# A change to a kernel

A Trainium2 kernel in raw Bass. Each change is traced through the code before it is run; then its result is given, and at the end why.

## The inputs

From the reference program:

~~~python
kernel_name = 'mk_cond_resid_d4_seqx_r4_8ca259'
~~~

The reference program's inputs, by name, type and shape:

~~~text
x: float32 [64, 64, 512]
itok_B_0_3: int32 [64]
itok_B_0_6: int32 [64]
itok_B_0_7: int32 [64]
itok_B_1_198: int32 [64]
L0_cond_W_base: float32 [512, 512]
L0_cond_Wt: float32 [512, 512]
L0_cond_A: float32 [4, 16, 512]
L0_cond_B_w: float32 [4, 512, 16]
L0_cond_Wp: float32 [512, 512]
L0_cond_scaling: float32 [4]
L1_cond_W: float32 [512, 512]
L1_cond_A: float32 [8, 16, 512]
L1_cond_Bm: float32 [8, 512, 16]
L1_cond_scalings: float32 [8]
L2_cond_weights: float32 [8, 64, 64]
L3_cond_weights: float32 [200, 64, 64]
~~~

## The kernel

This version passes the check below. Parts that the changes do not touch are left out, as marked.

~~~python
from contextlib import ExitStack
import concourse.bass as bass
from concourse import mybir
ALU = mybir.AluOpType
ACT = mybir.ActivationFunctionType
F32 = mybir.dt.float32
F32R = mybir.dt.float32r
I32 = mybir.dt.int32
PART = 128
BATCH = 64
SEQ = 64
D = 512
RANK = 16
E0 = 4
E1 = 8
E2 = 8
E3 = 200
KC = D // PART
PAIRS = BATCH * SEQ // PART
QUAD = 4
# ... lines 21 to 27 stand in the diff
def wait(eng, sem, value):
    if not isinstance(value, int) or value > 0:
        eng.wait_ge(sem, value)
def build(nc, x, e0_ids, e1_ids, e2_ids, e3_ids, w_base, w_t, a0, b0, w_p, s0, w1, a1, b1, s1, w2, w3, out):
    ctx = ExitStack()
    with ctx:
        def sb(name, shape, dt=F32, of=ctx):
# ... lines 35 to 44 stand in the diff
        g_code = sb("g_code", [1, QUADS], I32)
        lane = sb("lane", [PART, PAIRS], I32)
        lane64 = sb("lane64", [PART, PAIRS], I32)
        w3_rows = sb("w3_rows", [PART, PAIRS], I32)
        first = ExitStack()
        w1_sb = sb("w1_sb", [PART, KC, D], of=first)
# ... lines 51 to 63 stand in the diff
        wt = sb("wt", [PART, 2, KC, D], F32R)
        wb = sb("wb", [PART, 2, KC, D], F32R)
        g1 = sb("g1", [PART, 2, KC, D], F32R)
        a0_sb = sb("a0_sb", [R0, D])
        a1_sb = sb("a1_sb", [PART, D])
        b0_sb = sb("b0_sb", [PART, E0, KC, RANK])
        b1_sb = sb("b1_sb", [PART, E1, KC, RANK])
        s0_sb = sb("s0_sb", [PART, E0])
        s1_sb = sb("s1_sb", [PART, E1])
        w2_sb = sb("w2_sb", [PART, E2 // 2, SEQ])
        b0_by = sb("b0_by", [PART, 2, KC, E0, RANK], F32R)
        b0_now = sb("b0_now", [PART, KC, E0, RANK])
        b1_by = sb("b1_by", [PART, KC, E1, RANK])
        a0T = sb("a0T", [PART, 2, KC, R0], F32R)
# ... lines 78 to 92 stand in the diff
        w2_sel = sb("w2_sel", [PART, QUAD, SEQ])
        w3_now = sb("w3_now", [PART, QUAD, SEQ])
# ... lines 95 to 116 stand in the diff
        b_scaled = sem("b_scaled")
        w3_plus = sem("w3_plus")
        setup_ps = sem("setup_ps")
        setup_act = sem("setup_act")
        setup_dve = sem("setup_dve")
        table_out = sem("table_out")
        iota_set, code_step, code_set, rows_set = sem("iota_set"), sem("code_step"), sem("code_set"), sem("rows_set")
        w2_placed = sem("w2_placed")
        p_done, p_set = sem("p_done"), sem("p_set")
        x_in = [sem(f"x_in{h}") for h in range(2)]
        y_done, yh_set, yl_set = sem("y_done"), sem("yh_set"), sem("yl_set")
        z_rest, z_rest2 = sem("z_rest"), sem("z_rest2")
        u_placed = sem("u_placed")
        z_done, zh_set, zl_set = sem("z_done"), sem("zh_set"), sem("zl_set")
        v_in = [sem(f"v_in{u}") for u in range(QUAD)]
        v_twice = sem("v_twice")
        o_done, o_set = sem("o_done"), sem("o_set")
        o_out = [sem(f"o_out{h}") for h in range(2)]
# ... lines 135 to 152 stand in the diff
        def bank_of(name):
            return bank[ORDER[name]]
# ... lines 155 to 175 stand in the diff
                sp.dma_start(x_raw[:, 2 * h:2 * h + 2, :],
                             x_rows[:, bass.ds(QUAD * i + 2 * h, 2), :]).then_inc(x_in[h], 16)
            def store_last(u):
                sp.wait_ge(o_set, QUAD * (QUADS - 1) + u + 1)
                sp.dma_start(out_rows[:, PAIRS - QUAD + u, :], o_sb[:, u, :]).then_inc(o_out[u // 2], 16)
            def store(i, h):
                sp.wait_ge(o_set, QUAD * i + 2 * h + 2)
                sp.dma_start(out_rows[:, bass.ds(QUAD * i + 2 * h, 2), :],
                             o_sb[:, 2 * h:2 * h + 2, :]).then_inc(o_out[h], 16)
            for h in range(2):
                load(0, h)
            def fetch_v(i, u):
# ... lines 188 to 207 stand in the diff
                fetch_v(0, u)
            def turn(i):
# ... lines 210 to 219 left out
            for h in range(2):
                sp.wait_ge(o_out[h], 16 * (QUADS - 1) + 32)
        @block.gpsimd
        def _(pool):
            nc.gpsimd.memset(ident[:, :], 0.0).then_inc(ones_set, 1)
            nc.gpsimd.iota(lane[:, :], pattern=[[0, PAIRS]], base=0, channel_multiplier=1).then_inc(iota_set, 1)
            nc.gpsimd.memset(owner[:, :], 1.0).then_inc(ones_set, 1)
            pool.wait_ge(ones_set, 2)
            nc.gpsimd.affine_select(out=ident[:, :], in_=ident[:, :], compare_op=ALU.not_equal, fill=1.0,
                                    base=0, pattern=[[-1, PART]], channel_multiplier=1).then_inc(ident_set, 1)
            nc.gpsimd.affine_select(out=owner[:, :], in_=owner[:, :], compare_op=ALU.is_ge, fill=0.0,
                                    base=0, pattern=[[-RANK, E1]], channel_multiplier=1).then_inc(ones_set, 1)
# ... lines 232 to 240 stand in the diff
                        out=w3_all[:, j, :], out_offset=None, in_=w3_flat,
                        in_offset=bass.IndirectOffsetOnAxis(ap=w3_rows[:, j:j + 1], axis=0)
                    ).then_inc(w3_in[min(j // QUAD, 2)], 16)
# ... lines 244 to 266 stand in the diff
                for u in range(QUAD):
# ... lines 268 to 275 left out
        def _(act):
            def read(name, dst, src):
                act.wait_ge(setup_ps, place[name] + 1)
                nc.scalar.activation(dst, src, ACT.Copy).then_inc(setup_act, 1)
            def read_table(name, first_e, heads, src):
                read(name, u_tab[:, 0, :, first_e:first_e + heads, :].rearrange("p k e r -> p k (e r)"),
# ... lines 282 to 322 stand in the diff
                wait(act, o_done, QUAD * i + u - 1)
                nc.scalar.activation(yy[u % 2][:, :, 0, :],
                                     y_ps[u % 2][:, :].rearrange("p (k t) -> p k t", k=KC),
                                     ACT.Copy).then_inc(yh_set, 1)
            def copy_p(i):
                act.wait_ge(p_done, 2 * QUAD * (i + 1))
                wait(act, y_done, QUAD * (i - 1))
                for b in range(2):
                    rows = slice(SEQ * b, SEQ * b + SEQ)
                    nc.scalar.activation(p_mix[rows, bass.ds(p_slot(i), QUAD), rows],
                                         p_ps[rows, 0:QUAD * SEQ].rearrange("p (n d) -> p n d", d=SEQ),
                                         ACT.Copy).then_inc(p_set, 1)
# ... lines 335 to 340 left out
            def copy_out(i, u):
                act.wait_ge(o_done, QUAD * i + u + 1)
                wait(act, o_out[u // 2], 16 * i)
                nc.scalar.activation(o_sb[:, u, :], o_ps[u % 2][:, :], ACT.Copy).then_inc(o_set, 1)
            def step(i, u, last):
                act.wait_ge(z_done, QUAD * i + u + 1)
                wait(act, o_done, QUAD * i + u - 1)
                for b in range(2):
                    rows, toks = slice(ZR // 2 * b, ZR // 2 * b + ZR // 2), slice(SEQ * b, SEQ * b + SEQ)
                    nc.scalar.activation(z[u % 2][rows, toks], z_ps[rows, toks], ACT.Copy).then_inc(zh_set, 1)
                if u == 2 and not last:
                    copy_p(i + 1)
                if not (last and u == QUAD - 1):
                    high_y(i, u + 1)
# ... lines 355 to 365 stand in the diff
                step(0, u, False)
# ... lines 367 to 372 left out
        def _(dve):
# ... lines 374 to 380 left out
            for b in range(2):
                half = slice(SEQ * b, SEQ * b + SEQ)
                link(nc.vector.tensor_scalar(lane64[half, :], lane[half, :], float(-SEQ * b), None, ALU.add))
                last = nc.vector.scalar_tensor_tensor(
# ... lines 385 to 389 left out
            def scale(n, b_in, b_sb, b_by, s_sb):
                dve.wait_ge(b_in, 32)
                nc.vector.tensor_tensor(b_by[:, :, :, :].rearrange("p s e r -> p e s r"), b_sb[:, :, :, :],
                                        s_sb[:, :].unsqueeze(2).unsqueeze(3).to_broadcast([PART, n, KC, RANK]),
                                        ALU.mult).then_inc(b_scaled, 1)
            def read(name, dst, src, in1, op):
                dve.wait_ge(setup_ps, place[name] + 1)
                nc.vector.tensor_tensor(dst, src, in1, op).then_inc(setup_dve, 1)
            def low(dst, src, high, ready):
                dve.wait_ge(setup_act, ACT_DONE[ready])
                nc.vector.tensor_tensor(dst, src, high.bitcast(F32), ALU.subtract).then_inc(setup_dve, 1)
            def read_low(name, dst, src, high):
                dve.wait_ge(setup_act, ACT_DONE[name])
                read(name, dst, src, high.bitcast(F32), ALU.subtract)
# ... lines 404 to 441 stand in the diff
            ef = code_part[:, 0, :].rearrange("p (j b) -> p b j", b=2)
            link(nc.vector.scalar_tensor_tensor(out=ef_code[:, :], in0=ef[:, 1], scalar=float(E0 * E1),
                                                in1=ef[:, 0], op0=ALU.mult, op1=ALU.add))
            src, step_of = ids[0:1, 2, :], float(E2)
            for to in (code_part[:, 1, 0:BATCH // 2], code_part[:, 2, 0:BATCH // 4], g_code[:, :]):
                two = src.rearrange("p (j b) -> p b j", b=2)
                last = nc.vector.scalar_tensor_tensor(out=to, in0=two[:, 1], scalar=step_of, in1=two[:, 0],
                                                      op0=ALU.mult, op1=ALU.add)
                src, step_of = to, step_of * step_of
# ... lines 451 to 466 stand in the diff
                wait(dve, o_done, QUAD * i + u - 1)
                nc.vector.tensor_tensor(yy[u % 2][:, :, 1, :], y_ps[u % 2][:, :].rearrange("p (k t) -> p k t", k=KC),
                                        yy[u % 2][:, :, 0, :].bitcast(F32), ALU.subtract).then_inc(yl_set, 1)
            def low_z(i, u):
                half = ZR // 2
                for b in range(2):
                    rows, toks = slice(half * b, half * b + half), slice(SEQ * b, SEQ * b + SEQ)
                    nc.vector.tensor_tensor(z_part[ZR + half * b:ZR + half * (b + 1), 0, toks], z_ps[rows, toks],
                                            z[u % 2][rows, toks].bitcast(F32), ALU.subtract).then_inc(z_rest, 1)
# ... lines 476 to 506 left out
            def turn(i, last=False):
                for u in range(QUAD):
                    dve.wait_ge(zh_set, 2 * (QUAD * i + u + 1))
                    low_z(i, u)
                    if not (last and u == QUAD - 1):
                        low_y(i, u + 1)
                    if u == 0 and not last:
                        add_w3(i + 1)
# ... lines 515 to 531 stand in the diff
                turn(i)
            turn(QUADS - 1, last=True)
        @block.tensor
        def _(pe):
            def free_bank(name):
                last = None
                for before in list(ORDER)[:place[name]]:
                    if ORDER[before] == ORDER[name]:
                        last = before
                if last in ACT_DONE:
                    pe.wait_ge(setup_act, ACT_DONE[last])
                if last in DVE_DONE:
                    pe.wait_ge(setup_dve, DVE_DONE[last])
            def mm(dst, lhsT, rhs, start, stop):
                return nc.tensor.matmul(dst, lhsT, rhs, start=start, stop=stop)
            def product(dst, lhsT, rhs, chunks=KC):
                for k in range(chunks):
                    for a, b in ((0, 0), (0, 1), (1, 0)):
                        last = mm(dst, lhsT(a, k), rhs(b, k), k == 0 and a == b == 0, k == chunks - 1 and a == 1)
                return last
            def flip(name, src, chunks, rows=PART):
                for k in range(chunks):
# ... lines 554 to 598 stand in the diff
                last = nc.tensor.transpose(bank_of("w2T")[0:SEQ, PART * n:PART * n + PART],
                                           w2_sb[:, n, :], ident[:, :])
            last.then_inc(setup_ps, 1)
# ... lines 602 to 638 stand in the diff
                wait(pe, p_set, 2 * i)
            def token_mix(i):
                for u in range(QUAD):
                    for b in range(2):
                        rows = slice(SEQ * b, SEQ * b + SEQ)
                        mm(p_ps[rows, SEQ * u:SEQ * u + SEQ], w2_sel[rows, u, :], w3_now[rows, u, :],
                           True, True).then_inc(p_done, 1)
            def mix(i, u):
# ... lines 647 to 651 left out
                for k in range(KC):
                    cols = slice(PART * k, PART * k + PART)
                    last = mm(y_ps[u % 2][:, cols], x_raw[:, u, cols],
                              p_mix[:, bass.ds(p_slot(i) + u, 1), :].rearrange("p a d -> p (a d)"), True, True)
                last.then_inc(y_done, 1)
            def step(i, u, last):
# ... lines 658 to 672 left out
                for k in range(KC):
                    mm(o_ps[n][:, :], yy[n][:, k, 0, :], g01[:, 0, k, :], k == 0, False)
                    mm(o_ps[n][:, :], yy[n][:, k, 0, :], g01[:, 1, k, :], False, False)
                    mm(o_ps[n][:, :], yy[n][:, k, 1, :], g01[:, 0, k, :], False, False)
                pe.wait_ge(zl_set, 2 * (QUAD * i + u + 1))
# ... lines 678 to 688 stand in the diff
                step(0, u, False)
# ... lines 690 to 712 left out
~~~

## The check

Each version is built for the chip and then run in the instruction-level simulator with its race detector on. The run must end, and the outputs must be finite and agree with the reference within bounds. A version can fail by a data race, a semaphore race, a deadlock, NaN or inf, wrong values, a read of memory that it has not written, or a refusal by the build. The simulator fills memory that was never written with NaN and refuses most reads of bytes that still belong to an earlier tile.

## Change 1, to the kernel above

~~~diff
--- before.py
+++ after.py
@@ -21,7 +21,7 @@
 QUADS = PAIRS // QUAD
 R0 = E0 * RANK
 R1 = E1 * RANK
-T0_ROWS = E1 * R0
+EF = E0 * E1
 ZR = 4 * RANK
 def p_slot(i):
     return QUAD * (i & 1)
@@ -35,10 +35,12 @@
             return of.enter_context(nc.sbuf_tensor(name, shape, dt))
         def sem(name):
             return ctx.enter_context(nc.semaphore(name))
-        v_table = nc.dram_tensor("v_table", [T0_ROWS + R1, 2 * D], F32, kind="Internal").ap()
+        v_table = nc.dram_tensor("v_table", [R0 + R1, 2 * D], F32, kind="Internal").ap()
         ident = sb("ident", [PART, PART])
         ident2 = sb("ident2", [PART, SEQ])
+        fold = sb("fold", [PART, R0], F32R)
         owner = sb("owner", [PART, E1])
+        owner0 = sb("owner0", [PART, E0])
         ids = sb("ids", [PART, 4, BATCH], I32)
         code_part = sb("code_part", [1, 3, BATCH], I32)
         ef_code = sb("ef_code", [1, PAIRS], I32)
@@ -51,13 +53,14 @@
         wp_sb = sb("wp_sb", [PART, KC, D], of=first)
         first.close()
         g01 = sb("g01", [PART, 2, KC, D], F32R)
-        wb_sb = sb("wb_sb", [PART, KC, D])
-        wt_sb = sb("wt_sb", [PART, KC, D])
+        second = ExitStack()
+        wb_sb = sb("wb_sb", [PART, KC, D], of=second)
+        wt_sb = sb("wt_sb", [PART, KC, D], of=second)
+        second.close()
         u_sel = [sb(f"u_sel{n}", [PART, KC, 2, ZR], F32R) for n in range(2)]
+        v_sel = [sb(f"v_sel{u}", [PART, 2, D], F32R) for u in range(QUAD)]
         third = ExitStack()
         wpT = sb("wpT", [PART, 2, KC, D], F32R, of=third)
-        third.close()
-        t0_parts = sb("t0_parts", [PART, E1 // 2, 2, D], F32R, of=third)
         third.close()
         o_sb = sb("o_sb", [PART, QUAD, D])
         yy = [sb(f"yy{n}", [PART, KC, 2, PART], F32R) for n in range(2)]
@@ -78,15 +81,16 @@
         a1T = sb("a1T", [PART, 2, KC, R1], F32R)
         v0 = sb("v0", [R0, D])
         v0T = sb("v0T", [PART, 2, KC, 2, R0], F32R)
-        u0T = sb("u0T", [R0, D])
+        u0T = sb("u0T", [PART, D], F32R)
         gu1T = sb("gu1T", [PART, D])
+        gu1 = sb("gu1", [PART, KC, E1, RANK])
         v1 = sb("v1", [PART, D])
         v1_parts = sb("v1_parts", [PART, 2, D], F32R)
-        cross_all = sb("cross_all", [PART, E1, R0])
-        cross = sb("cross", [PART, 2, E1, R0], F32R)
-        v0g1 = sb("v0g1", [PART, D])
-        t0_sum = sb("t0_sum", [PART, 2, D])
-        u_tab = sb("u_tab", [PART, 2, KC, E0 + E1, RANK], F32R)
+        cross_all = sb("cross_all", [PART, E1, E0, RANK])
+        cross = sb("cross", [PART, 2, EF * RANK], F32R)
+        v0g1_parts = sb("v0g1_parts", [R0, 2, D], F32R)
+        up_sum = sb("up_sum", [PART, 2, EF * RANK])
+        u_tab = sb("u_tab", [PART, 2, KC, E0 + EF, RANK], F32R)
         w2T = sb("w2T", [PART, E2, SEQ])
         w3_all = sb("w3_all", [PART, PAIRS, SEQ])
         p_mix = sb("p_mix", [PART, 2 * QUAD, PART])
@@ -95,22 +99,24 @@
         x_raw = sb("x_raw", [PART, QUAD, D])
         z = [sb(f"z{n}", [PART, PART], F32R) for n in range(2)]
         z_part = sb("z_part", [PART, 2, PART])
-        v_sel = [sb(f"v_sel{u}", [PART, 2, D], F32R) for u in range(QUAD)]
         y_ps = [ctx.enter_context(nc.psum_tensor(f"y_ps{n}", [PART, D], F32)) for n in range(2)]
-        spare_ps = [ctx.enter_context(nc.psum_tensor(f"spare_ps{n}", [PART, D], F32)) for n in range(2)]
         o_ps = [ctx.enter_context(nc.psum_tensor(f"o_ps{n}", [PART, D], F32)) for n in range(2)]
         z_ps = ctx.enter_context(nc.psum_tensor("z_ps", [PART, D], F32))
         p_ps = ctx.enter_context(nc.psum_tensor("p_ps", [PART, D], F32))
-        bank = [y_ps[0][:, :], spare_ps[0][:, :], y_ps[1][:, :], spare_ps[1][:, :],
-                o_ps[0][:, :], o_ps[1][:, :], z_ps[:, :], p_ps[:, :]]
+        spare_ps = [ctx.enter_context(nc.psum_tensor(f"spare_ps{n}", [PART, D], F32)) for n in range(2)]
+        bank = [y_ps[0][:, :], p_ps[:, :], y_ps[1][:, :], spare_ps[0][:, :],
+                o_ps[0][:, :], o_ps[1][:, :], z_ps[:, :], spare_ps[1][:, :]]
         ones_set = sem("ones_set")
         ident_set = sem("ident_set")
         ident2_set = sem("ident2_set")
         zero_set = sem("zero_set")
         ids_in, e3_in = sem("ids_in"), sem("e3_in")
-        a1_in, w1_in, wb_in = sem("a1_in"), sem("w1_in"), sem("wb_in")
+        a1_in = sem("a1_in")
+        w1_in = [sem(f"w1_in{k}") for k in range(KC)]
+        wb_in = [sem(f"wb_in{k}") for k in range(KC)]
         a0_in, wt_in = sem("a0_in"), sem("wt_in")
-        wp_in = [sem(f"wp_in{h}") for h in range(2)]
+        wp_in = sem("wp_in")
+        wt_split = sem("wt_split")
         b0_in, b1_in, w2_in = sem("b0_in"), sem("b1_in"), sem("w2_in")
         w3_in = [sem(f"w3_in{n}") for n in range(3)]
         w1_plus, wb_plus = sem("w1_plus"), sem("wb_plus")
@@ -135,18 +141,19 @@
         x_rows = x.rearrange("(n b) s d -> n (b s) d", b=2).rearrange("n p d -> p n d")
         out_rows = out.rearrange("(n b) s d -> n (b s) d", b=2).rearrange("n p d -> p n d")
         w3_flat = w3.rearrange("e c d -> (e c) d")
-        ORDER = {"wpT_0": 0, "wpT_1": 1, "wpT_2": 2, "wpT_3": 3, "v0": 4, "a1T": 1, "g1_0": 5, "v0T": 2,
-                 "g1_1": 6, "g1_2": 7, "g1_3": 0, "cross": 3, "w2T": 2, "a0T": 4, "v1": 0, "v0g1": 6, "gu1T": 7,
-                 "g01_0": 1, "t0_0": 2, "t0_1": 3, "t0_2": 4, "t0_3": 5, "gu1": 6, "u0T": 7,
-                 "g01_1": 0, "u0": 1, "g01_2": 2, "g01_3": 3}
-        ACT_STEPS = ["wpT_0", "b0_high", "wpT_1", "wpT_2", "wpT_3", "v0", "a1T", "g1_0", "v0T", "g1_1",
-                     "g1_2", "g1_3", "wb_high_0", "wb_high_1", "a0T", "cross_high", "v1", "v1_high",
-                     "wt_high", "v0g1", "gu1T", "g01_0", "t0_0_high", "t0_1_high", "t0_2_high", "t0_3_high",
-                     "gu1", "u0T", "g01_1", "u0", "g01_2", "g01_3"]
-        DVE_STEPS = ["wpT_0", "wpT_1", "wpT_2", "wpT_3", "b0_low", "a1T", "v0T", "g1_0", "g1_1",
-                     "g1_2", "g1_3", "wb_low_0", "wb_low_1", "cross", "cross_low", "w2T_0", "w2T", "v1_low", "a0T",
-                     "wt_low", "g01_0", "t0_0", "t0_1", "t0_0_low", "t0_2", "t0_1_low", "t0_3", "t0_2_low",
-                     "t0_3_low", "gu1", "g01_1", "u0", "g01_2", "g01_3"]
+        ORDER = {"g1_0": 0, "a1T": 1, "g1_1": 2, "wpT_0": 3, "wpT_1": 0, "wpT_2": 1, "wpT_3": 2,
+                 "v0": 3, "g1_2": 0, "g1_3": 1, "w2T": 2, "a0T": 3, "v0T": 0, "v1": 2, "gu1T": 1, "cross": 3,
+                 "v0g1": 2, "u0T": 0, "gu1": 3, "u0": 1, "up_0": 0, "up_1": 2, "up_2": 3, "up_3": 1,
+                 "g01_0": 6, "g01_1": 4, "g01_2": 5, "g01_3": 7}
+        ACT_STEPS = ["g1_0", "wb_high_0", "a1T", "g1_1", "wb_high_1", "b0_high",
+                     "wpT_0", "wpT_1", "wpT_2", "wpT_3", "wb_high_2", "wb_high_3", "wt_high", "v0", "g1_2", "g1_3",
+                     "a0T", "v0T", "v1", "v1_high", "gu1T", "cross_high", "v0g1", "u0T", "gu1", "u0",
+                     "up_0", "up_1", "up_2", "up_3", "g01_0", "g01_1", "g01_2", "g01_3"]
+        DVE_STEPS = ["g1_0", "wb_low_0", "a1T", "g1_1", "wb_low_1", "b0_low",
+                     "wpT_0", "wpT_1", "wpT_2", "wpT_3", "wb_low_2", "wb_low_3", "g1_2", "g1_3", "w2T_0", "w2T",
+                     "a0T", "v0T", "v1_low", "cross", "cross_low", "v0g1", "u0T", "u0",
+                     "up_sum_0", "up_sum_1", "up_0", "up_sum_2", "up_1", "up_sum_3", "up_2", "up_3",
+                     "g01_0", "g01_1", "g01_2", "g01_3"]
         ACT_DONE = {name: n + 1 for n, name in enumerate(ACT_STEPS)}
         DVE_DONE = {name: n + 1 for n, name in enumerate(DVE_STEPS)}
         place = {name: n for n, name in enumerate(ORDER)}
@@ -155,21 +162,20 @@
         block = ctx.enter_context(nc.Block())
         @block.sync
         def _(sp):
-            wp_rows = w_p.rearrange("(c p) d -> p c d", p=PART)
-            sp.dma_start(wp_sb[:, 0:2, :], wp_rows[:, 0:2, :]).then_inc(wp_in[0], 16)
-            sp.dma_start(ids[:, 3, :], e3_ids.partition_broadcast(PART)).then_inc(e3_in, 16)
-            sp.dma_start(wp_sb[:, 2:4, :], wp_rows[:, 2:4, :]).then_inc(wp_in[1], 16)
-            sp.dma_start(b0_sb[:, :, :, :], b0.rearrange("e (p s) r -> p e s r", s=KC)).then_inc(b0_in, 16)
-            sp.dma_start(s0_sb[:, :], s0.partition_broadcast(PART)).then_inc(b0_in, 16)
-            sp.dma_start(w1_sb[:, :, :], w1.rearrange("(c p) d -> p c d", p=PART)).then_inc(w1_in, 16)
-            for n, t in enumerate((e0_ids, e1_ids, e2_ids)):
-                sp.dma_start(ids[:, n, :], t.partition_broadcast(PART)).then_inc(ids_in, 16)
-            sp.dma_start(a1_sb[:, :], a1.rearrange("f r d -> (f r) d")).then_inc(a1_in, 16)
-            sp.dma_start(wb_sb[:, :, :], w_base.rearrange("(c p) d -> p c d", p=PART)).then_inc(wb_in, 16)
-            sp.dma_start(b1_sb[:, :, :, :], b1.rearrange("e (p s) r -> p e s r", s=KC)).then_inc(b1_in, 16)
-            sp.dma_start(s1_sb[:, :], s1.partition_broadcast(PART)).then_inc(b1_in, 16)
-            sp.dma_start(a0_sb[:, :], a0.rearrange("e r d -> (e r) d")).then_inc(a0_in, 16)
-            sp.dma_start(w2_sb[:, :, :], w2.rearrange("(n g) c d -> (g c) n d", g=2)).then_inc(w2_in, 16)
+            w1_rows = w1.rearrange("(c p) d -> p c d", p=PART)
+            wb_rows = w_base.rearrange("(c p) d -> p c d", p=PART)
+            def load_w1(k):
+                cols = slice(PART * k, PART * k + PART)
+                sp.dma_start(w1_sb[:, :, cols], w1_rows[:, :, cols]).then_inc(w1_in[k], 16)
+            def load_wb(k):
+                sp.dma_start(wb_sb[:, k, :], wb_rows[:, k, :]).then_inc(wb_in[k], 16)
+            for k in range(2):
+                load_w1(k)
+                load_wb(k)
+            sp.dma_start(wp_sb[:, :, :], w_p.rearrange("(c p) d -> p c d", p=PART)).then_inc(wp_in, 16)
+            for k in range(2, KC):
+                load_w1(k)
+                load_wb(k)
             sp.dma_start(wt_sb[:, :, :], w_t.rearrange("(c p) d -> p c d", p=PART)).then_inc(wt_in, 16)
             def load(i, h):
                 wait(sp, y_done, QUAD * (i - 1) + 2 * h + 2)
@@ -188,20 +194,19 @@
                 wait(sp, o_done, QUAD * (i - 1) + u + 1)
                 code = sp.value_load(ef_code[0:1, bass.ds(QUAD * i + u, 1)], min_val=0, max_val=(E0 * E1) ** 2 - 1)
                 for b in range(2):
-                    ef = (code >> (5 * b)) & (E0 * E1 - 1)
+                    e = (code >> (5 * b)) & (E0 - 1)
                     f = (code >> (5 * b + 2)) & (E1 - 1)
-                    for part, row in ((0, ef * RANK), (1, f * RANK + T0_ROWS)):
+                    for part, row in ((0, e * RANK), (1, f * RANK + R0)):
                         to = 32 * b + 16 * part
                         sp.dma_start(v_sel[u][to:to + RANK, :, :].rearrange("p h d -> p (h d)").bitcast(F32),
                                      v_table[bass.ds(row, RANK), :]).then_inc(v_in[u], 16)
             sp.wait_ge(setup_dve, DVE_DONE["v1_low"])
-            sp.dma_start(v_table[T0_ROWS:, :],
+            sp.dma_start(v_table[R0:, :],
                          v1_parts[:, :, :].rearrange("p h d -> p (h d)").bitcast(F32)).then_inc(table_out, 16)
-            for n in range(E1 // 2):
-                sp.wait_ge(setup_dve, DVE_DONE[f"t0_{n}_low"])
-                sp.dma_start(v_table[PART * n:PART * n + PART, :],
-                             t0_parts[:, n, :, :].rearrange("p h d -> p (h d)").bitcast(F32)).then_inc(table_out, 16)
-            sp.wait_ge(table_out, 16 * (1 + E1 // 2))
+            sp.wait_ge(setup_dve, DVE_DONE["v0g1"])
+            sp.dma_start(v_table[0:R0, :],
+                         v0g1_parts[:, :, :].rearrange("p h d -> p (h d)").bitcast(F32)).then_inc(table_out, 16)
+            sp.wait_ge(table_out, 32)
             sp.wait_ge(zero_set, 3 + QUAD)
             sp.wait_ge(code_set, 1)
             for u in range(QUAD):
@@ -232,9 +237,6 @@
             pool.wait_ge(ones_set, 3)
             nc.gpsimd.affine_select(out=owner[:, :], in_=owner[:, :], compare_op=ALU.is_ge, fill=0.0,
                                     base=RANK - 1, pattern=[[RANK, E1]], channel_multiplier=-1).then_inc(ident_set, 1)
-            for t in z:
-                nc.gpsimd.memset(t[:, :].bitcast(F32), 0.0).then_inc(zero_set, 1)
-            nc.gpsimd.memset(p_mix[:, :, :], 0.0).then_inc(zero_set, 1)
             def gather_w3(pairs):
                 for j in pairs:
                     pool.indirect_dma_start(
@@ -244,23 +246,37 @@
             def place_u(i, u):
                 code = pool.value_load(ef_code[0:1, bass.ds(QUAD * i + u, 1)], min_val=0, max_val=(E0 * E1) ** 2 - 1)
                 for b in range(2):
-                    for part, e in ((0, (code >> (5 * b)) & (E0 - 1)), (1, ((code >> (5 * b + 2)) & (E1 - 1)) + E0)):
+                    for part, e in ((0, (code >> (5 * b)) & (E0 - 1)), (1, ((code >> (5 * b)) & (EF - 1)) + E0)):
                         col = 32 * b + 16 * part
                         nc.gpsimd.tensor_copy(
                             u_sel[u % 2][:, :, :, col:col + RANK],
                             u_tab[:, :, :, bass.ds(e, 1), :].rearrange("p h k a r -> p k h (a r)")
                         ).then_inc(u_placed, 1)
+            def add_identity(k):
+                pool.wait_ge(w1_in[k], 16)
+                blk = w1_sb[:, k, PART * k:PART * k + PART]
+                nc.gpsimd.tensor_tensor(blk, blk, ident[:, :], ALU.add).then_inc(w1_plus, 1)
+                pool.wait_ge(wb_in[k], 16)
+                blk = wb_sb[:, k, PART * k:PART * k + PART]
+                nc.gpsimd.tensor_tensor(blk, blk, ident[:, :], ALU.add).then_inc(wb_plus, 1)
+            for k in range(2):
+                add_identity(k)
+            for t in z:
+                nc.gpsimd.memset(t[:, :].bitcast(F32), 0.0).then_inc(zero_set, 1)
+            nc.gpsimd.memset(p_mix[:, :, :], 0.0).then_inc(zero_set, 1)
+            for k in range(2, KC):
+                add_identity(k)
             pool.wait_ge(rows_set, 1)
             gather_w3(range(0, QUAD))
-            pool.wait_ge(wb_in, 16)
-            for k in range(KC):
-                blk = wb_sb[:, k, PART * k:PART * k + PART]
-                nc.gpsimd.tensor_tensor(blk, blk, ident[:, :], ALU.add).then_inc(wb_plus, 1)
+            pool.wait_ge(setup_act, ACT_DONE["wt_high"])
+            nc.gpsimd.tensor_tensor(wt[:, 1, :, :], wt_sb[:, :, :], wt[:, 0, :, :].bitcast(F32),
+                                    ALU.subtract).then_inc(wt_split, 1)
+            gather_w3(range(QUAD, 2 * QUAD))
+            pool.wait_ge(wt_split, 1)
             for t in v_sel:
                 nc.gpsimd.memset(t[:, 1, :].bitcast(F32), 0.0).then_inc(zero_set, 1)
-            gather_w3(range(QUAD, 2 * QUAD))
             pool.wait_ge(code_set, 1)
-            pool.wait_ge(setup_dve, DVE_DONE["u0"])
+            pool.wait_ge(setup_dve, DVE_DONE["up_3"])
             for u in range(2):
                 place_u(0, u)
             for i in range(QUADS):
@@ -282,41 +298,51 @@
                      src.rearrange("p (k r) -> p k r", k=KC))
             def high(dst, src):
                 nc.scalar.activation(dst, src, ACT.Copy).then_inc(setup_act, 1)
+            sc = nc.scalar
+            sc.dma_start(ids[:, 3, :], e3_ids.partition_broadcast(PART)).then_inc(e3_in, 16)
+            sc.dma_start(a1_sb[:, :], a1.rearrange("f r d -> (f r) d")).then_inc(a1_in, 16)
+            sc.dma_start(b0_sb[:, :, :, :], b0.rearrange("e (p s) r -> p e s r", s=KC)).then_inc(b0_in, 16)
+            sc.dma_start(s0_sb[:, :], s0.partition_broadcast(PART)).then_inc(b0_in, 16)
+            for n, t in enumerate((e0_ids, e1_ids, e2_ids)):
+                sc.dma_start(ids[:, n, :], t.partition_broadcast(PART)).then_inc(ids_in, 16)
+            sc.dma_start(w2_sb[:, :, :], w2.rearrange("(n g) c d -> (g c) n d", g=2)).then_inc(w2_in, 16)
+            sc.dma_start(a0_sb[:, :], a0.rearrange("e r d -> (e r) d")).then_inc(a0_in, 16)
+            sc.dma_start(b1_sb[:, :, :, :], b1.rearrange("e (p s) r -> p e s r", s=KC)).then_inc(b1_in, 16)
+            sc.dma_start(s1_sb[:, :], s1.partition_broadcast(PART)).then_inc(b1_in, 16)
+            def high_wb(k):
+                act.wait_ge(wb_plus, k + 1)
+                high(wb[:, 0, k, :], wb_sb[:, k, :])
+            def read_g1(k):
+                read(f"g1_{k}", g1[:, 0, k, :], bank_of(f"g1_{k}"))
+            read_g1(0)
+            high_wb(0)
+            read("a1T", a1T[:, 0, :, :].rearrange("p k r -> p (k r)"), bank_of("a1T"))
+            read_g1(1)
+            high_wb(1)
+            act.wait_ge(b_scaled, 1)
+            high(b0_by[:, 0, :, :, :], b0_now[:, :, :, :])
             for s in range(KC):
                 read(f"wpT_{s}", wpT[:, 0, s, :], bank_of(f"wpT_{s}"))
-                if s == 0:
-                    act.wait_ge(b_scaled, 1)
-                    high(b0_by[:, 0, :, :, :], b0_now[:, :, :, :])
+            high_wb(2)
+            high_wb(3)
+            act.wait_ge(wt_in, 16)
+            high(wt[:, 0, :, :], wt_sb[:, :, :])
             read("v0", v0[:, :], bank_of("v0")[0:R0, :])
-            read("a1T", a1T[:, 0, :, :].rearrange("p k r -> p (k r)"), bank_of("a1T"))
-            for k in range(KC):
-                read(f"g1_{k}", g1[:, 0, k, :], bank_of(f"g1_{k}"))
-                if k == 0:
-                    read("v0T", v0T[:, 0, :, :, :], bank_of("v0T")[:, 0:KC * R0].rearrange("p (k r) -> p k r", k=KC)
-                         .unsqueeze(2).to_broadcast([PART, KC, 2, R0]))
-            act.wait_ge(wb_plus, KC)
-            for h in range(2):
-                high(wb[:, 0, 2 * h:2 * h + 2, :], wb_sb[:, 2 * h:2 * h + 2, :])
+            read_g1(2)
+            read_g1(3)
             read("a0T", a0T[:, 0, :, :].rearrange("p k r -> p (k r)"), bank_of("a0T")[:, 0:KC * R0])
-            act.wait_ge(setup_dve, DVE_DONE["cross"])
-            high(cross[:, 0, :, :], cross_all[:, :, :])
+            read("v0T", v0T[:, 0, :, :, :], bank_of("v0T")[:, 0:KC * R0].rearrange("p (k r) -> p k r", k=KC)
+                 .unsqueeze(2).to_broadcast([PART, KC, 2, R0]))
             read("v1", v1[:, :].rearrange("p (n s) -> p s n", s=KC),
                  bank_of("v1").rearrange("p (s n) -> p s n", s=KC))
             act.wait_ge(setup_act, ACT_DONE["v1"])
             high(v1_parts[:, 0, :], v1[:, :])
-            act.wait_ge(wt_in, 16)
-            high(wt[:, 0, :, :], wt_sb[:, :, :])
-            read("v0g1", v0g1[:, :], bank_of("v0g1"))
             read("gu1T", gu1T[:, :], bank_of("gu1T"))
-            read("g01_0", g01[:, 0, 0, :], bank_of("g01_0"))
-            for n in range(E1 // 2):
-                act.wait_ge(setup_dve, DVE_DONE[f"t0_{n}"])
-                high(t0_parts[:, n, 0, :], t0_sum[:, n % 2, :])
-            read_table("gu1", E0, E1, bank_of("gu1"))
-            read("u0T", u0T[:, :], bank_of("u0T")[0:R0, :])
-            read("g01_1", g01[:, 0, 1, :], bank_of("g01_1"))
-            read_table("u0", 0, E0, bank_of("u0")[:, 0:KC * R0])
-            read("g01_2", g01[:, 0, 2, :], bank_of("g01_2"))
+            act.wait_ge(setup_dve, DVE_DONE["cross"])
+            high(cross[:, 0, :], cross_all[:, :, :, :].rearrange("p f e r -> p (f e r)"))
+            read("v0g1", v0g1_parts[:, 0, :], bank_of("v0g1")[0:R0, :])
+            read("u0T", u0T[0:R0, :], bank_of("u0T")[0:R0, :])
+            read("gu1", gu1[:, :, :, :].rearrange("p k f r -> p (k f r)"), bank_of("gu1"))
             def high_y(i, u):
                 i, u = i + u // QUAD, u % QUAD
                 act.wait_ge(y_done, QUAD * i + u + 1)
@@ -355,11 +381,15 @@
                 if not (last and u == QUAD - 1):
                     double_v(i, u + 1)
                 copy_out(i, u)
+            act.wait_ge(zero_set, 3)
+            copy_p(0)
+            read_table("u0", 0, E0, bank_of("u0")[:, 0:KC * R0])
+            for k in range(KC):
+                act.wait_ge(setup_dve, DVE_DONE[f"up_sum_{k}"])
+                high(u_tab[:, 0, k, E0:, :].rearrange("p e r -> p (e r)"), up_sum[:, k % 2, :])
+            for t in range(KC):
+                read(f"g01_{t}", g01[:, 0, t, :], bank_of(f"g01_{t}"))
             act.wait_ge(zero_set, 3 + QUAD)
-            act.wait_ge(setup_dve, DVE_DONE["wt_low"])
-            copy_p(0)
-            read("g01_3", g01[:, 0, 3, :], bank_of("g01_3"))
-            act.wait_ge(table_out, 16 * (1 + E1 // 2))
             high_y(0, 0)
             double_v(0, 0)
             for u in range(QUAD):
@@ -404,38 +434,39 @@
             def read_low_table(name, first_e, heads, src):
                 now = u_tab[:, :, :, first_e:first_e + heads, :].rearrange("p h k e r -> p h k (e r)")
                 read_low(name, now[:, 1], src.rearrange("p (k r) -> p k r", k=KC), now[:, 0])
+            def low_wb(k):
+                low(wb[:, 1, k, :], wb_sb[:, k, :], wb[:, 0, k, :], f"wb_high_{k}")
+            def low_g1(k):
+                read_low(f"g1_{k}", g1[:, 1, k, :], bank_of(f"g1_{k}"), g1[:, 0, k, :])
             scale(E0, b0_in, b0_sb, b0_now, s0_sb)
+            low_g1(0)
+            low_wb(0)
+            read_low("a1T", a1T[:, 1, :, :].rearrange("p k r -> p (k r)"), bank_of("a1T"),
+                     a1T[:, 0, :, :].rearrange("p k r -> p (k r)"))
+            low_g1(1)
+            low_wb(1)
+            low(b0_by[:, 1, :, :, :], b0_now[:, :, :, :], b0_by[:, 0, :, :, :], "b0_high")
             for s in range(KC):
                 read_low(f"wpT_{s}", wpT[:, 1, s, :], bank_of(f"wpT_{s}"), wpT[:, 0, s, :])
-            low(b0_by[:, 1, :, :, :], b0_now[:, :, :, :], b0_by[:, 0, :, :, :], "b0_high")
             dve.wait_ge(ident_set, 2)
-            dve.wait_ge(w1_in, 16)
-            for k in range(KC):
-                blk = w1_sb[:, k, PART * k:PART * k + PART]
-                nc.vector.tensor_tensor(blk, blk, ident[:, :], ALU.add).then_inc(w1_plus, 1)
             for b in range(2):
                 half = slice(SEQ * b, SEQ * b + SEQ)
                 nc.vector.tensor_copy(ident2[half, :], ident[half, half]).then_inc(ident2_set, 1)
-            read_low("a1T", a1T[:, 1, :, :].rearrange("p k r -> p (k r)"), bank_of("a1T"),
-                     a1T[:, 0, :, :].rearrange("p k r -> p (k r)"))
-            read_low("v0T", v0T[:, 1, :, :, :], bank_of("v0T")[:, 0:KC * R0].rearrange("p (k r) -> p k r", k=KC)
-                     .unsqueeze(2).to_broadcast([PART, KC, 2, R0]), v0T[:, 0, :, :, :])
-            for k in range(KC):
-                read_low(f"g1_{k}", g1[:, 1, k, :], bank_of(f"g1_{k}"), g1[:, 0, k, :])
+                nc.vector.tensor_copy(fold[half, :], ident[half, half]).then_inc(ident2_set, 1)
+            nc.vector.tensor_tensor(owner0[:, :], owner[:, 0:E0], owner[:, E0:], ALU.add).then_inc(ident2_set, 1)
+            low_wb(2)
+            low_wb(3)
             scale(E1, b1_in, b1_sb, b1_by, s1_sb)
-            for h in range(2):
-                low(wb[:, 1, 2 * h:2 * h + 2, :], wb_sb[:, 2 * h:2 * h + 2, :], wb[:, 0, 2 * h:2 * h + 2, :],
-                    f"wb_high_{h}")
-            read("cross", cross_all[:, :, :], bank_of("cross")[:, 0:R0].unsqueeze(1).to_broadcast([PART, E1, R0]),
-                 owner[:, :].unsqueeze(2).to_broadcast([PART, E1, R0]), ALU.mult)
-            low(cross[:, 1, :, :], cross_all[:, :, :], cross[:, 0, :, :], "cross_high")
+            low_g1(2)
+            low_g1(3)
             w2_bank = bank_of("w2T")[0:SEQ, :].rearrange("p (g c) -> p g c", c=SEQ)
             eye = ident[0:SEQ, 0:SEQ].unsqueeze(1).to_broadcast([SEQ, E2, SEQ])
             for b in range(2):
                 read("w2T", w2T[SEQ * b:SEQ * b + SEQ, :, :], w2_bank, eye, ALU.add)
-            low(v1_parts[:, 1, :], v1[:, :], v1_parts[:, 0, :], "v1_high")
             read_low("a0T", a0T[:, 1, :, :].rearrange("p k r -> p (k r)"), bank_of("a0T")[:, 0:KC * R0],
                      a0T[:, 0, :, :].rearrange("p k r -> p (k r)"))
+            read_low("v0T", v0T[:, 1, :, :, :], bank_of("v0T")[:, 0:KC * R0].rearrange("p (k r) -> p k r", k=KC)
+                     .unsqueeze(2).to_broadcast([PART, KC, 2, R0]), v0T[:, 0, :, :, :])
             dve.wait_ge(ids_in, 48)
             link(nc.vector.scalar_tensor_tensor(out=code_part[:, 0, :], in0=ids[0:1, 1, :], scalar=float(E0),
                                                 in1=ids[0:1, 0, :], op0=ALU.mult, op1=ALU.add))
@@ -451,16 +482,13 @@
                 if to.shape[1] > QUADS:
                     link(last)
             last.then_inc(code_set, 1)
-            low(wt[:, 1, :, :], wt_sb[:, :, :], wt[:, 0, :, :], "wt_high")
-            read_low("g01_0", g01[:, 1, 0, :], bank_of("g01_0"), g01[:, 0, 0, :])
-            for n in range(E1 // 2):
-                if n >= 2:
-                    dve.wait_ge(setup_dve, DVE_DONE[f"t0_{n - 2}_low"])
-                read(f"t0_{n}", t0_sum[:, n % 2, :], bank_of(f"t0_{n}"), v0g1[:, :], ALU.add)
-                if n > 0:
-                    low(t0_parts[:, n - 1, 1, :], t0_sum[:, (n - 1) % 2, :], t0_parts[:, n - 1, 0, :],
-                        f"t0_{n - 1}_high")
-            low(t0_parts[:, n, 1, :], t0_sum[:, n % 2, :], t0_parts[:, n, 0, :], f"t0_{n}_high")
+            low(v1_parts[:, 1, :], v1[:, :], v1_parts[:, 0, :], "v1_high")
+            dve.wait_ge(ident2_set, 5)
+            read("cross", cross_all[:, :, :, :],
+                 bank_of("cross")[:, 0:R1].rearrange("p (f r) -> p f r", r=RANK)
+                 .unsqueeze(2).to_broadcast([PART, E1, E0, RANK]),
+                 owner0[:, :].unsqueeze(1).unsqueeze(3).to_broadcast([PART, E1, E0, RANK]), ALU.mult)
+            low(cross[:, 1, :], cross_all[:, :, :, :].rearrange("p f e r -> p (f e r)"), cross[:, 0, :], "cross_high")
             def low_y(i, u):
                 i, u = i + u // QUAD, u % QUAD
                 dve.wait_ge(yh_set, QUAD * i + u + 1)
@@ -515,17 +543,31 @@
                         code = load_g(i + 1)
                     if u < 2 and not last:
                         place_w2(i + 1, code, range(2 * u, 2 * u + 2))
-            dve.wait_ge(ident2_set, 2)
             add_w3(0)
-            dve.wait_ge(zero_set, 3)
             dve.wait_ge(setup_dve, DVE_DONE["w2T"])
             dve.wait_ge(code_set, 1)
             place_w2(0, load_g(0), range(QUAD))
-            read_low_table("gu1", E0, E1, bank_of("gu1"))
-            read_low("g01_1", g01[:, 1, 1, :], bank_of("g01_1"), g01[:, 0, 1, :])
+            read_low("v0g1", v0g1_parts[:, 1, :], bank_of("v0g1")[0:R0, :], v0g1_parts[:, 0, :])
+            read_low("u0T", u0T[R0:, :], bank_of("u0T")[0:R0, :], u0T[0:R0, :])
             read_low_table("u0", 0, E0, bank_of("u0")[:, 0:KC * R0])
-            read_low("g01_2", g01[:, 1, 2, :], bank_of("g01_2"), g01[:, 0, 2, :])
-            read_low("g01_3", g01[:, 1, 3, :], bank_of("g01_3"), g01[:, 0, 3, :])
+            def sum_up(k):
+                if k == 0:
+                    dve.wait_ge(setup_act, ACT_DONE["gu1"])
+                if k >= 2:
+                    dve.wait_ge(setup_dve, DVE_DONE[f"up_{k - 2}"])
+                read(f"up_{k}", up_sum[:, k % 2, :].rearrange("p (f e r) -> p f e r", f=E1, e=E0),
+                     bank_of(f"up_{k}").rearrange("p (f e r) -> p f e r", f=E1, e=E0),
+                     gu1[:, k, :, :].unsqueeze(2).to_broadcast([PART, E1, E0, RANK]), ALU.add)
+            def low_up(k):
+                low(u_tab[:, 1, k, E0:, :].rearrange("p e r -> p (e r)"), up_sum[:, k % 2, :],
+                    u_tab[:, 0, k, E0:, :].rearrange("p e r -> p (e r)"), f"up_{k}")
+            sum_up(0)
+            for k in range(1, KC):
+                sum_up(k)
+                low_up(k - 1)
+            low_up(KC - 1)
+            for t in range(KC):
+                read_low(f"g01_{t}", g01[:, 1, t, :], bank_of(f"g01_{t}"), g01[:, 0, t, :])
             low_y(0, 0)
             turn(0)
             with dve.Fori(1, QUADS - 1) as i:
@@ -554,45 +596,46 @@
                     last = nc.tensor.transpose(bank_of(name)[:, rows * k:rows * k + rows],
                                                src[:, PART * k:PART * k + PART], ident[0:rows, 0:rows])
                 last.then_inc(setup_ps, 1)
-            def g01_rows(t):
-                free_bank(f"g01_{t}")
-                product(bank_of(f"g01_{t}"), lambda a, k: wb[:, a, k, PART * t:PART * t + PART],
-                        lambda b, k: g1[:, b, k, :]).then_inc(setup_ps, 1)
-            def keep_warm(count):
-                for _ in range(count):
-                    nc.tensor.transpose(p_ps[:, 0:PART], ident[:, :], ident[:, :])
-            pe.wait_ge(ident_set, 1)
-            keep_warm(12)
-            for h in range(2):
-                pe.wait_ge(wp_in[h], 16)
-                for s in range(KC):
-                    for o in range(2 * h, 2 * h + 2):
-                        last = nc.tensor.transpose(bank_of(f"wpT_{s}")[:, PART * o:PART * o + PART],
-                                                   wp_sb[:, o, s::KC], ident[:, :])
-                    if h == 1:
-                        last.then_inc(setup_ps, 1)
-            keep_warm(24)
-            pe.wait_ge(setup_dve, DVE_DONE["b0_low"])
-            product(bank_of("v0")[0:R0, :], lambda a, s: b0_by[:, a, s, :, :].rearrange("p e r -> p (e r)"),
-                    lambda b, s: wpT[:, b, s, :]).then_inc(setup_ps, 1)
-            pe.wait_ge(a1_in, 16)
-            free_bank("a1T")
-            flip("a1T", a1_sb, KC)
-            pe.wait_ge(w1_plus, KC)
-            for k in range(KC):
+            def flip_w1(k):
                 free_bank(f"g1_{k}")
+                pe.wait_ge(w1_plus, k + 1)
+                pe.wait_ge(w1_in[k], 16)
                 for o in range(KC):
                     last = nc.tensor.transpose(bank_of(f"g1_{k}")[:, PART * o:PART * o + PART],
                                                w1_sb[:, o, PART * k:PART * k + PART], ident[:, :])
                 last.then_inc(setup_ps, 1)
-                if k == 0:
-                    free_bank("v0T")
-                    pe.wait_ge(setup_act, ACT_DONE["v0"])
-                    flip("v0T", v0, KC, R0)
-            free_bank("cross")
-            pe.wait_ge(setup_dve, DVE_DONE["v0T"])
-            product(bank_of("cross")[:, 0:R0], lambda a, k: a1T[:, a, k, :],
-                    lambda b, k: v0T[:, b, k, 0, :]).then_inc(setup_ps, 1)
+            def g01_step(k):
+                pe.wait_ge(setup_dve, max(DVE_DONE[f"g1_{k}"], DVE_DONE[f"wb_low_{k}"]))
+                for t in range(KC):
+                    for a, b in ((0, 0), (0, 1), (1, 0)):
+                        last = mm(bank_of(f"g01_{t}"), wb[:, a, k, PART * t:PART * t + PART], g1[:, b, k, :],
+                                  k == 0 and a == b == 0, k == KC - 1 and a == 1)
+                    if k == KC - 1:
+                        last.then_inc(setup_ps, 1)
+            def keep_warm(count):
+                for _ in range(count):
+                    nc.tensor.transpose(spare_ps[1][:, 0:PART], ident[:, :], ident[:, :])
+            pe.wait_ge(ident_set, 1)
+            keep_warm(20)
+            flip_w1(0)
+            pe.wait_ge(a1_in, 16)
+            flip("a1T", a1_sb, KC)
+            flip_w1(1)
+            g01_step(0)
+            pe.wait_ge(wp_in, 16)
+            for s in range(KC):
+                free_bank(f"wpT_{s}")
+                for o in range(KC):
+                    last = nc.tensor.transpose(bank_of(f"wpT_{s}")[:, PART * o:PART * o + PART],
+                                               wp_sb[:, o, s::KC], ident[:, :])
+                last.then_inc(setup_ps, 1)
+            g01_step(1)
+            free_bank("v0")
+            pe.wait_ge(setup_dve, DVE_DONE["wpT_3"])
+            product(bank_of("v0")[0:R0, :], lambda a, s: b0_by[:, a, s, :, :].rearrange("p e r -> p (e r)"),
+                    lambda b, s: wpT[:, b, s, :]).then_inc(setup_ps, 1)
+            flip_w1(2)
+            flip_w1(3)
             pe.wait_ge(w2_in, 16)
             free_bank("w2T")
             for n in range(E2 // 2):
@@ -602,37 +645,31 @@
             pe.wait_ge(a0_in, 16)
             free_bank("a0T")
             flip("a0T", a0_sb, KC, R0)
+            free_bank("v0T")
+            pe.wait_ge(setup_act, ACT_DONE["v0"])
+            flip("v0T", v0, KC, R0)
             free_bank("v1")
             pe.wait_ge(b_scaled, 2)
             for s in range(KC):
                 last = nc.tensor.transpose(bank_of("v1")[:, PART * s:PART * s + PART],
                                            b1_by[:, s, :, :].rearrange("p e r -> p (e r)"), ident[:, :])
             last.then_inc(setup_ps, 1)
+            free_bank("gu1T")
+            pe.wait_ge(setup_dve, DVE_DONE["wb_low_3"])
+            product(bank_of("gu1T"), lambda a, k: a1T[:, a, k, :], lambda b, k: wb[:, b, k, :]).then_inc(setup_ps, 1)
+            free_bank("cross")
+            pe.wait_ge(setup_dve, DVE_DONE["v0T"])
+            product(bank_of("cross")[:, 0:R1], lambda a, k: v0T[:, a, k, :, :].rearrange("p t r -> p (t r)"),
+                    lambda b, k: a1T[:, b, k, :]).then_inc(setup_ps, 1)
             free_bank("v0g1")
             pe.wait_ge(setup_dve, DVE_DONE["g1_3"])
-            product(bank_of("v0g1"), lambda a, k: v0T[:, a, k, :, :].rearrange("p t r -> p (t r)"),
+            product(bank_of("v0g1")[0:R0, :], lambda a, k: v0T[:, a, k, 0, :],
                     lambda b, k: g1[:, b, k, :]).then_inc(setup_ps, 1)
-            free_bank("gu1T")
-            pe.wait_ge(setup_dve, DVE_DONE["wb_low_1"])
-            product(bank_of("gu1T"), lambda a, k: a1T[:, a, k, :], lambda b, k: wb[:, b, k, :]).then_inc(setup_ps, 1)
-            g01_rows(0)
-            pe.wait_ge(setup_dve, DVE_DONE["v1_low"])
-            for n in range(E1 // 2):
-                free_bank(f"t0_{n}")
-                product(bank_of(f"t0_{n}"), lambda a, k: cross[:, a, 2 * n:2 * n + 2, :].rearrange("p f r -> p (f r)"),
-                        lambda b, k: v1_parts[:, b, :], chunks=1).then_inc(setup_ps, 1)
-            free_bank("gu1")
-            pe.wait_ge(setup_act, ACT_DONE["gu1T"])
-            flip("gu1", gu1T, KC)
             free_bank("u0T")
-            pe.wait_ge(setup_dve, DVE_DONE["wt_low"])
+            pe.wait_ge(setup_dve, DVE_DONE["a0T"])
+            pe.wait_ge(wt_split, 1)
             product(bank_of("u0T")[0:R0, :], lambda a, k: a0T[:, a, k, :],
                     lambda b, k: wt[:, b, k, :]).then_inc(setup_ps, 1)
-            g01_rows(1)
-            free_bank("u0")
-            pe.wait_ge(setup_act, ACT_DONE["u0T"])
-            flip("u0", u0T, KC, R0)
-            g01_rows(2)
             def token_ready(i):
                 pe.wait_ge(w2_placed, 2 * QUAD * (i + 1))
                 pe.wait_ge(w3_plus, i + 1)
@@ -678,11 +715,27 @@
                 pe.wait_ge(v_twice, QUAD * i + u + 1)
                 mm(o_ps[n][:, :], z[n][:, :], v_sel[u][:, 0, :], False, False)
                 mm(o_ps[n][:, :], z[n][:, :], v_sel[u][:, 1, :], False, True).then_inc(o_done, 1)
-            pe.wait_ge(setup_act, ACT_DONE["u0T"])
+            pe.wait_ge(setup_act, ACT_DONE["gu1T"])
             token_ready(0)
             token_mix(0)
-            g01_rows(3)
-            pe.wait_ge(setup_dve, DVE_DONE["u0"])
+            free_bank("gu1")
+            flip("gu1", gu1T, KC)
+            free_bank("u0")
+            pe.wait_ge(setup_dve, DVE_DONE["u0T"])
+            pe.wait_ge(ident2_set, 5)
+            pe.wait_ge(p_set, 2)
+            for k in range(KC):
+                last = mm(bank_of("u0")[:, R0 * k:R0 * k + R0], u0T[:, PART * k:PART * k + PART], fold[:, :], True, True)
+            last.then_inc(setup_ps, 1)
+            pe.wait_ge(setup_dve, DVE_DONE["cross_low"])
+            for k in range(KC):
+                free_bank(f"up_{k}")
+                for b in range(2):
+                    last = mm(bank_of(f"up_{k}"), u0T[:, PART * k:PART * k + PART], cross[:, b, :], b == 0, b == 1)
+                last.then_inc(setup_ps, 1)
+            g01_step(2)
+            g01_step(3)
+            pe.wait_ge(setup_dve, DVE_DONE["up_sum_3"])
             mix(0, 0)
             pe.wait_ge(setup_dve, DVE_DONE["g01_3"])
             for u in range(QUAD):
~~~

### Trace

1. The hunks, in order.
- Constants: `T0_ROWS` becomes `EF` = 32. `v_table` shrinks to R0 + R1 = 192 rows.
- SBUF: `fold`, `owner0`, `gu1`, `up_sum` and `v0g1_parts` are new. `u_tab` grows to 36 heads and `u0T` to 128 rows. `wb_sb` and `wt_sb` move into `second`, which closes before `u_sel` and `v_sel`.
- PSUM: the `bank` list is permuted (`p_ps` is 1, `spare_ps[1]` is 7). Semaphores `w1_in[k]`, `wb_in[k]` and `wt_split` are added.
- `ORDER`, `ACT_STEPS` and `DVE_STEPS` are rewritten.
- SP: chunked loads, new table writes, row index `e`. Pool: `add_identity`, the `wt` low part, memsets moved.
- ACT: small loads and new reads. DVE: new lows, `fold`, `cross`, `sum_up`. PE: `g01_step` accumulates across other work.

2. Do the `setup_ps` counts match? PE issues g1_0, a1T, g1_1, wpT_0..3, v0, g1_2, g1_3, w2T, a0T, v0T, v1, gu1T, cross, v0g1, u0T, gu1, u0, up_0..3, g01_0..3. `ORDER` has the same 28 names in the same order. g01 groups increment only at k = 3, in t order. The counts agree.

3. Do the ACT and DVE counts match? DVE runs sum 0, sum 1, low 0, sum 2, low 1, sum 3, low 2, low 3. The list reads up_sum_0, up_sum_1, up_0, up_sum_2, up_1, up_sum_3, up_2, up_3. `sum_up(2)` overwrites slot 0 after DVE_DONE["up_0"], and `low_up(0)` had waited for ACT's read. ACT's names from g1_0 to g01_3 also follow its code.

4. PSUM reuse. g01 holds banks 6, 4, 5, 7 from `g01_step(0)` on; no other `ORDER` name uses 4 to 7, and `keep_warm` writes bank 7 earlier on PE. `token_mix(0)` writes bank 1 after ACT_DONE["gu1T"], gu1T's only reader. u0 reuses bank 1 after `pe.wait_ge(p_set, 2)`. up_3 there waits for u0's two readers. `mix(0, 0)` on bank 0 waits for up_sum_3, the last read of the up banks. z_ps and o_ps are covered by DVE_DONE["g01_3"], which includes ACT's read.

5. Is there a cycle around `copy_p(0)`? ACT reads gu1 before `copy_p(0)`. PE does `token_mix(0)`, then gu1, and only then waits for p_set 2. DVE places w2 after cross_low, whose ACT high part precedes this. The chain advances.

6. Pool `add_identity` reads `ident` soon after `affine_select`. `pool.wait_ge(ones_set, 3)` is met by a select issued after the ident select. The Trainium skill's GPSIMD page warns about partitions written by a different core. Here ident is read on the same partitions, hence by the core that wrote them. `flip_w1(k)` waits for w1_plus k+1 and w1_in[k]; its columns are exactly chunk k.

7. The new product. `owner0[p, e]` adds owner columns e and e+4, matching v0T's two copies of 64 rows. `cross` is laid out (f, e, r), head index e + 4f, as `code & (EF - 1)` gives. `fold` stacks two identities, so u0T high plus low gives u0. `up_sum` rows are 512 elements, one bank. `v0g1_parts` halves are both written before the SP wait for DVE_DONE["v0g1"]. These values are right.

8. The aliasing. `wb_sb` is 4·512·4 = 8 KiB, as is `wt_sb`. Taking the base of `second` as 0, wb_sb is 0..8K and wt_sb 8K..16K. After the close, u_sel[n] is 4·2·64·4 = 2 KiB each, filling 0..4K. v_sel[u] is 2·512·4 = 4 KiB each: v_sel[0] 4..8K, v_sel[1] 8..12K, v_sel[2] 12..16K, v_sel[3] 16..20K. Then `third` starts at 20K, so wpT touches none of them. v_sel[0][:, 1, :] is therefore 6..8K, which is `wb_sb[:, 3, :]`.

9. The other engines' readers of wb_sb[:, 3, :] are ACT's `high_wb(3)` and DVE's `low_wb(3)`, the latter as in0 of the subtract that signals wb_low_3 = setup_dve 12. The writer is Pool's `nc.gpsimd.memset(t[:, 1, :].bitcast(F32), 0.0)`. Does something put the memset after the DVE read? Pool waits for setup_act ≥ 13 (wt_high), then wt_split 1. ACT order gives wb_high_3 = 12, so ACT's read is finished. wt_split is Pool's own subtract, which protects wt_sb only.

10. Might wt_high imply wb_low_3 indirectly? ACT's last PE wait before wt_high is wpT_3, setup_ps 7. PE before that waited at most for g1_1's readers, DVE 4, and wb_low_0. `high_wb(2)`, `high_wb(3)` and wt_high wait for wb_plus and wt_in, neither of them from DVE. `rows_set` belongs to DVE's w3 row work ahead of the lows. The second gather adds no DVE wait. Nothing carries setup_dve 12 to Pool; its DVE_DONE wait ("up_3") comes after the memsets. The two accesses are unordered.

11. How close is it? DVE reaches low_wb(3) after small copies and low_wb(2), while Pool first does a 2048-element subtract and four gathers. By time the read probably lands first, so finite values could be right, but no semaphore says so.

12. Other overlays: u_sel is written after up_3, well after all wb lows. v_sel fetches wait for table_out 32, whose v1_low wait lies after wb_low_3. g01 over w1_sb/wp_sb is written after the last transpose. o_sb and yy over wpT follow the v0 product. These close.

13. Weighing: counts, banks and algebra close. The remaining fault is Pool's memset of v_sel[0][:, 1, :] against DVE's read of wb_sb[:, 3, :], unordered on every schedule. A detector judging by semaphore order should report a data race; one judging only by overlap in time might not.

Verdict before the run: it fails with a data race (chance of passing: 24 in 100).

### Result

The version failed with a data race.

~~~text
RaceCondition: Single-core race (core 0)
WRITE(v_sel0) without proper synchronization with prior op READ(wb_sb) which is DVE instruction #22, but this WRITE is only synchronized with DVE instructions through #9.
Prior Instruction I-2978 : DVE TensorTensor wait:S[setup_act]>=12 out=[dt.float32r@wb_set+3584:[[4096, 128], [1, 512]]] in=[dt.float32@wb_sb_set+1536:[[2048, 128], [1, 512]], dt.float32@wb_set+1536:[[4096, 128], [1, 512]]] op=AluOpType.subtract  update:S[setup_dve]++1
Current Instruction I-883 :  PL Memset wait:S[wt_split]>=1 out=[dt.float32@v_sel0_set+512:[[1024, 128], [1, 512]]] mode=Const constant=0  update:S[zero_set]++1
~~~

## Trying a fix

Step 9 found it. The message's write is Pool's memset of `v_sel0` from element 512; the read is DVE's `low_wb(3)` of `wb_sb` from element 1536. Pool is synchronized only through DVE #9, and the read is #22. Pool needs `DVE_DONE["wb_low_3"]` before its `v_sel` memsets; no other overlay lacks a wait.

~~~diff
--- before.py
+++ after.py
@@ -274,4 +274,5 @@
             gather_w3(range(QUAD, 2 * QUAD))
             pool.wait_ge(wt_split, 1)
+            pool.wait_ge(setup_dve, DVE_DONE["wb_low_3"])
             for t in v_sel:
                 nc.gpsimd.memset(t[:, 1, :].bitcast(F32), 0.0).then_inc(zero_set, 1)
~~~

The wait for `setup_dve` 12 puts all four memsets after the last DVE read of `wb_sb`; the existing waits cover ACT and the reads of `wt_sb`. No count or address changes. A cycle is the new risk, but DVE reaches `low_wb(3)` with Pool's help only from `add_identity` and earlier work, all issued before the wait. The other banks and overlays close, so a fault hidden behind this one is the main doubt. Chance of passing: 88 in 100.

The patched version passed the check.

The run confirms that the added wait removes the reported race and that nothing else in the check then fails, a deadlock included; the patched version was not run on a chip. The patch cures the fault. It holds all four memsets, though `v_sel[0]` alone overlays `wb_sb`: the other three could run before this wait, an overlap given up. The fetches and `place_u` already wait for later DVE steps.

## Why change 1 failed

The deciding rule is that a write to reused bytes needs semaphore order, direct or through a chain of waits, after the prior reads of those bytes by every other engine. It comes from the check's race detector, and the Trainium skill's overview likewise calls unsynced concurrent access to the same memory a real hazard.

Before the change `v_sel` stood after `z_part` and `wb_sb` was in no closed stack, so the memset touched other bytes. On a chip an early memset could zero the chunk and make `wb[:, 1, 3, :]` the negated high part (not run).

The trace in hindsight. No step needs correcting for the verdict. Steps 8 to 10 decide it and hold. Recounted: `wb_high_3` = 12 on ACT, `wb_low_3` = 12 on DVE, `wt_high` = 13, `wpT_3` = `setup_ps` 7, 28 names in `ORDER`.

Step 10 places `rows_set` ahead of the lows, which leans on left-out DVE lines. Step 11 guesses at timing. Step 13 left open whether order or overlap in time is judged; the message speaks of missing synchronization. The patched version passes with one added wait, in line with a single remaining fault.

To carry over. When staging tiles are moved into a scope that closes before other tiles are allocated, lay out the bytes and check that each write to a new tile, memsets included, is ordered, by its own wait or through a chain of waits, after every access by other engines to the old bytes it covers, not only after those of the engine whose count happens to be at hand.
